# A change to a kernel

A Trainium2 kernel in Tile for eight cores. Each change is traced through the code before it is run; then its result is given, and at the end why.

## The inputs

From the reference program:

~~~python
kernel_name = 'mk_prb_d1_jaxref_r4_7d77a6'
~~~

The reference program's inputs, by name, type and shape, before any split over the cores:

~~~text
L0_attn_queries: bfloat16 [4, 1024, 256]
L0_attn_Wq: bfloat16 [256, 1024]
L0_attn_Wkv: bfloat16 [256, 2048]
L0_attn_Wout: bfloat16 [1024, 256]
L0_attn_bout: bfloat16 [256]
L0_ffn_w_gate: bfloat16 [704, 256]
L0_ffn_w_up: bfloat16 [704, 256]
L0_ffn_w_down: bfloat16 [256, 704]
~~~

## The kernel

This version passes the check below. Parts that the changes do not touch are left out, as marked.

~~~python
import numpy as np
from concourse import bass, mybir
from concourse.libnrt import (
    PhysicalAddress,
    get_dma_mask_from_physical,
    logical_to_physical_core_id,
)
from concourse.masks import make_identity
BF = mybir.dt.bfloat16
F32 = mybir.dt.float32
ALU = mybir.AluOpType
ACT = mybir.ActivationFunctionType
AX = mybir.AxisListType
ENG = mybir.EngineType
NTOK = 1024
HALF = 512
NP = 4
NKT = 8
RN22 = float(2.0**22)
SIXTH = float((1.0 + 2.0**-21) / 6.0)
GUARD_MID = float(127 << 23)
GUARD_DEV = float(96 << 23)
T0 = 17.5
def input_shard_spec():
    return {
        "L0_attn_queries": (("core_a", "core_b"), None, None),
        "L0_ffn_w_gate": (("core_a", "core_b", "hbm"), None),
        "L0_ffn_w_up": (("core_a", "core_b", "hbm"), None),
        "L0_ffn_w_down": (("core_a", "core_b", "hbm"), None),
    }
def _rope_tables():
    inv = 1.0 / 10000.0 ** (np.arange(0, 32, 2, dtype=np.float32) / np.float32(32))
    ang = np.arange(NTOK, dtype=np.float32)[:, None] * inv[None, :].astype(np.float32)
    cos, sin = np.cos(ang).astype(np.float32), np.sin(ang).astype(np.float32)
    c = np.ones((64, NTOK), np.float32)
    s = np.zeros((64, NTOK), np.float32)
    c[0:32:2], c[1:32:2] = cos.T, cos.T
    s[0:32:2], s[1:32:2] = -sin.T, sin.T
    tab = np.stack([np.concatenate([c, c]), np.concatenate([s, s])], axis=1)
    return tab
class Op:
    def __init__(self, eng, cost, fn, deps=(), bg=None, lat=0.2, ring=None):
        self.eng, self.cost, self.fn, self.deps, self.bg, self.lat, self.ring = eng, cost, fn, list(deps), bg, lat, ring
        self.costs = eng if isinstance(eng, dict) else {"DVE": cost, "ACT": cost - 0.1} if eng == "any" else {eng: cost}
        self.end = None
        self.after = []
        self.readers = []
class Planner:
    def __init__(self, t0, rings):
        self.t = {e: t0 for e in ("PE", "DVE", "ACT", "Pool", "SP")}
        self.rings = {k: [[] for _ in range(n)] for k, n in rings.items()}
        self.fill, self.smm, self.pend = [], [], []
    def add(self, *a, **k):
        op = Op(*a, **k)
        (self.smm if op.ring == "s" else self.fill if op.eng == "PE" else self.pend).append(op)
        return op
    def ready(self, op, eng):
        t = self.t[eng]
        for d in op.deps:
            if d.end is None:
                return None
            t = max(t, d.end + (d.lat if d.eng_used != eng or eng != "PE" else 0))
        if op.ring:
            for d in self.rings[op.ring][0]:
# ... lines 65 to 70 left out
    def emit(self, op, eng, start):
        if op.ring:
            r = self.rings[op.ring]
            r.pop(0)
            r.append(op.readers)
        op.eng_used = eng
        op.end = start + op.costs[eng]
        self.t[eng] = op.end
        op.fn(eng)
    def pick(self, eng):
        best = None
        bgs = None
        for op in self.pend:
            if eng not in op.costs:
                continue
            t = self.ready(op, eng)
            if t is None:
                continue
            if len(op.costs) > 1:
                t += 0.25 if eng == "ACT" else op.costs[eng] - min(op.costs.values())
            if op.bg is None:
                if best is None or t < best[0]:
                    best = (t, op)
            else:
                key = (max(t, self.t[eng] + 0.05), op.bg)
                if bgs is None or key < bgs[0]:
# ... lines 97 to 100 left out
    def pick_pe(self):
        c = None
        for i, op in enumerate(self.fill[: self.window]):
            t = self.ready(op, "PE")
            if t is not None and (c is None or t + self.skip * i < c[2]):
                c = (t, op, t + self.skip * i)
        if self.smm:
            t = self.ready(self.smm[0], "PE")
            if t is not None and (c is None or t <= c[0] + self.s_bias):
                return t, self.smm[0]
        return c and c[:2]
    def run(self):
        while self.fill or self.smm or self.pend:
            c = []
            p = self.pick_pe()
            if p:
                c.append((p[0], 1, "PE", p[1]))
            for i, e in enumerate(("DVE", "ACT", "Pool", "SP")):
                p = self.pick(e)
                if p:
                    c.append((p[0], 2 + i, e, p[1]))
            t, _, eng, op = min(c, key=lambda x: x[:2])
            if op.ring == "s":
                self.smm.remove(op)
                self.emit(op, eng, t + (0 if self.last_s else 0.2))
                self.last_s = True
            else:
                (self.fill if eng == "PE" else self.pend).remove(op)
                if eng == "PE":
                    self.last_s = False
                self.emit(op, eng, t)
def kernel(tc, ins, outs):
    nc = tc.nc
    x_in = ins["L0_attn_queries"]
    wq_in, wkv_in = ins["L0_attn_Wq"], ins["L0_attn_Wkv"]
    wo_in, bo_in = ins["L0_attn_Wout"], ins["L0_attn_bout"]
    wg_in, wu_in, wd_in = ins["L0_ffn_w_gate"], ins["L0_ffn_w_up"], ins["L0_ffn_w_down"]
    out = outs[0]
    groups = [list(range(8))]
    import ml_dtypes
    table = nc.inline_tensor(_rope_tables().astype(ml_dtypes.bfloat16), name="rope_table")
# ... lines 142 to 144 left out
    with ExitStack() as es:
        const = es.enter_context(tc.sbuf_pool(name="const", bufs=1))
# ... lines 147 to 151 left out
        dram = es.enter_context(tc.tile_pool(name="dram", bufs=1, space=bass.MemoryType.DRAM))
        psS = es.enter_context(tc.psum_pool(name="psS", bufs=3))
        psM = es.enter_context(tc.psum_pool(name="psM", bufs=2))
        xt = const.tile([128, 8, 256], BF, name="xt")
        wq = const.tile([128, 2, 512], BF, name="wq")
        wk = const.tile([128, 2, 512], BF, name="wk")
        wv = const.tile([128, 2, 512], BF, name="wv")
        tab = const.tile([128, 2, NTOK], BF, name="tab")
        wf = const.tile([128, 3, 176], BF, name="wf")
        bo = const.tile([128, 256], BF, name="bo")
        wo = const.tile([128, 2, 4, 256], BF, name="wo")
        def load_x(eng, t, n, sel):
            eng.dma_start(
                out=xt[:, t : t + n, :],
                in_=x_in[0, bass.ds(sel * HALF + (t % 4) * 128, n * 128), :].rearrange("(t p) d -> p t d", p=128),
            )
        wcols = lambda w, o: w[:, bass.ds(hh * 512 + o, 512)].rearrange("(c p) n -> p c n", p=128)
        with tc.manual_schedule(engines={ENG.SP, ENG.Activation}):
            load_x(nc.sync, 0, 2, oth)
# ... lines 171 to 173 left out
            load_x(nc.scalar, 4, 4, hh)
            nc.sync.dma_start(out=tab[:, :, 0:512], in_=table[:, :, bass.ds(oth * HALF, HALF)])
            nc.scalar.dma_start(out=wv[:], in_=wcols(wkv_in, 1024))
            nc.sync.dma_start(out=tab[:, :, 512:1024], in_=table[:, :, bass.ds(hh * HALF, HALF)])
            for i, w in enumerate((wg_in, wu_in, wd_in)):
                nc.sync.dma_start(out=wf[:, i, :], in_=w[:, :].flatten().rearrange("(p f) -> p f", p=128))
            nc.sync.dma_start(out=bo[:], in_=bo_in[None, :].broadcast_to((128, 256)))
            nc.sync.dma_start(out=wo[:, 0], in_=wo_in[bass.ds(hh * 512, 512), :].rearrange("(c p) n -> p c n", p=128))
            nc.sync.dma_start(out=wo[:, 1], in_=wo_in[bass.ds(oth * 512, 512), :].rearrange("(c p) n -> p c n", p=128))
            zeros = const.tile([128, 512], BF, name="zeros")
            nc.vector.memset(zeros[:], 0.0)
            eps = const.tile([128, 1], F32, name="eps")
            nc.vector.memset(eps[:], 1e-5)
            warm = const.tile([128, 1], F32, name="warm")
            nc.scalar.activation(out=warm[:], in_=eps[:], func=ACT.Sqrt)
        ident = const.tile([128, 128], BF, name="ident")
        make_identity(nc, ident[:])
        V = const.tile([128, NKT, 8, 65], BF, name="V")
        nc.gpsimd.memset(V[:, :, :, 64:65], 1.0)
        ones = const.tile([128, 1], BF, name="ones")
        nc.gpsimd.memset(ones[:], 1.0)
        wqs = const.tile([128, 2, 128], BF, name="wqs")
        wks = const.tile([128, 2, 128], BF, name="wks")
        def swap_cols(eng, dst, src):
            a, b_ = (t.rearrange("p c (n two) -> p c n two", two=2) for t in (src, dst))
            for j in range(2):
                eng.tensor_copy(out=b_[:, :, :, j], in_=a[:, :, :, 1 - j])
        swap_cols(nc.gpsimd, wks[:], wk[:, :, 0:128])
        swap_cols(nc.gpsimd, wqs[:], wq[:, :, 0:128])
        mv = const.tile([128, 8, 2], F32, name="mv")
        rstd = const.tile([128, 8], F32, name="rstd")
        nb = const.tile([128, 8], F32, name="nb")
        xn = const.tile([128, 8, 256], BF, name="xn")
        xnT = const.tile([128, 2, NTOK], BF, name="xnT")
        def ln_stats(ts):
            sts = []
            for t in ts:
                sts.append(small.tile([128, 6], F32, name=f"st{t % 4}"))
                nc.vector.bn_stats(out=sts[-1][:], in_=xt[:, t, :])
            for t, st in zip(ts, sts):
                nc.vector.bn_aggr(out=mv[:, t, :], in_=st[:])
        def ln_rstd(b, neg):
            bs = slice(b * 4, b * 4 + 4)
            sd = small.tile([128, 4], F32, name="sd")
            nc.scalar.activation(out=sd[:], in_=mv[:, bs, 1], func=ACT.Sqrt, bias=eps[:])
            nc.vector.reciprocal(out=rstd[:, bs], in_=sd[:])
            if neg:
                nc.vector.scalar_tensor_tensor(out=nb[:, bs], in0=mv[:, bs, 0], scalar=-1.0, in1=rstd[:, bs], op0=ALU.mult, op1=ALU.mult)
        def ln_xn(t, eng):
            if eng is nc.scalar:
                nc.scalar.activation(out=xn[:, t, :], in_=xt[:, t, :], func=ACT.Identity, scale=rstd[:, t : t + 1], bias=nb[:, t : t + 1])
            else:
                eng.tensor_scalar(
                    out=xn[:, t, :], in0=xt[:, t, :], scalar1=mv[:, t, 0:1], scalar2=rstd[:, t : t + 1],
                    op0=ALU.subtract, op1=ALU.mult,
                )
        def job_xT(tp, act):
            ps = psM.tile([128, 2, 2, 128], BF, name="m", tag="m")
            for i in range(2):
                for c in range(2):
                    nc.tensor.transpose(out=ps[:, c, i, :], in_=xn[:, tp * 2 + i, c * 128 : c * 128 + 128], identity=ident[:])
            (nc.scalar.copy if act else nc.vector.tensor_copy)(
                out=xnT[:, :, tp * 256 : tp * 256 + 256], in_=ps[:].rearrange("p c i q -> p c (i q)")
            )
        pl = Planner(T0, {"m": 2, "s": 3})
        pl.window, pl.s_bias, pl.skip, pl.last_s = 8, 0.1, 0.1, False
        add = pl.add
        E = {"DVE": nc.vector, "ACT": nc.scalar, "Pool": nc.gpsimd, "SP": nc.sync}
        def copy(eng, out, in_):
            (nc.scalar.copy if eng == "ACT" else nc.vector.tensor_copy)(out=out, in_=in_)
        def mtile(shape, dt):
            return psM.tile(shape, dt, name="m", tag="m")
        QT = const.tile([128, NP, NTOK], BF, name="QT")
        KT = const.tile([128, NP, NTOK], BF, name="KT")
        done = {}
        def proj(ps, w, sl):
            for c in range(2):
                nc.tensor.matmul(ps, lhsT=w[:, c, :], rhs=xnT[:, c, sl], start=c == 0, stop=c == 1)
        def qk0(name, w, ws, dst, qb, deps):
            sl = slice(qb * 512, qb * 512 + 512)
            d = {}
            def mm(i, m):
                def f(_):
                    d["ps", i] = mtile([128, 512], F32)
                    proj(d["ps", i][:], m, sl)
                return f
            def t1(_):
                d["t1"] = rope.tile([128, 512], BF, name="t1")
                nc.vector.tensor_tensor(out=d["t1"][:], in0=d["ps", 0][:], in1=tab[:, 0, sl], op=ALU.mult)
            def ev(eng):
                d["t2"] = rope.tile([128, 512], BF, name="t2")
                copy(eng, d["t2"][:], d["ps", 1][:])
            def t2(_):
                nc.vector.tensor_tensor(out=d["t2"][:], in0=d["t2"][:], in1=tab[:, 1, sl], op=ALU.mult)
            def ad(_):
                nc.vector.tensor_tensor(out=dst[:, 0, sl], in0=d["t1"][:], in1=d["t2"][:], op=ALU.add)
# ... lines 270 to 276 left out
        def qk(name, w, dst, p, qb, due):
            sl = slice(qb * 512, qb * 512 + 512)
            d = {}
            def mm(_):
                d["ps"] = mtile([128, 512], F32)
                proj(d["ps"][:], w[:, :, p * 128 : p * 128 + 128], sl)
            def ev(eng):
                d["raw"] = rope.tile([128, 512], BF, name="raw")
                copy(eng, d["raw"][:], d["ps"][:])
            def sw(_):
                d["sw"] = rope.tile([128, 512], BF, name="sw")
                r2, s2 = (t[:].rearrange("(n two) f -> n two f", two=2) for t in (d["raw"], d["sw"]))
                for j in range(2):
                    nc.sync.dma_start(out=s2[:, j, :], in_=r2[:, 1 - j, :])
            def t1(eng):
                E[eng].tensor_tensor(out=dst[:, p, sl], in0=d["raw"][:], in1=tab[:, 0, sl], op=ALU.mult)
            def t2(eng):
                E[eng].tensor_tensor(out=d["sw"][:], in0=d["sw"][:], in1=tab[:, 1, sl], op=ALU.mult)
            def ad(eng):
                E[eng].tensor_tensor(out=dst[:, p, sl], in0=dst[:, p, sl], in1=d["sw"][:], op=ALU.add)
# ... lines 297 to 306 left out
        def ringdep(k):
            return list(rings[k][0])
        def used(k, ops):
            rings[k] = rings[k][1:] + [ops]
        def v(kt):
            d = {}
            def mm(_):
                d["ps"] = mtile([128, 512], F32)
                for c in range(2):
                    nc.tensor.matmul(d["ps"][:], lhsT=xnT[:, c, kt * 128 : kt * 128 + 128], rhs=wv[:, c, :], start=c == 0, stop=c == 1)
            def ev(eng):
                copy(eng, V[:, kt, :, 0:64], d["ps"][:].rearrange("p (h d) -> p h d", d=64))
            a = add("PE", 0.5, mm, [xTop[kt // 2]], ring="m")
            a.readers = [add("any", 0.58, ev, [a])]
            done["V", kt] = a.readers[0]
        def xT(tp):
            d = {}
            def mm(_):
                d["ps"] = mtile([128, 2, 2, 128], BF)
                for i in range(2):
                    for c in range(2):
                        nc.tensor.transpose(out=d["ps"][:, c, i, :], in_=xn[:, tp * 2 + i, c * 128 : c * 128 + 128], identity=ident[:])
            def ev(eng):
                copy(eng, xnT[:, :, tp * 256 : tp * 256 + 256], d["ps"][:].rearrange("p c i q -> p c (i q)"))
            a = add("PE", 0.3, mm, [xnop[tp * 2], xnop[tp * 2 + 1]], ring="m")
            xTop[tp] = add("any", 0.4, ev, [a])
            a.readers = [xTop[tp]]
        def quant(src, dst, n, deps, due):
            nb_ = n // 16
            P = 128
# ... lines 337 to 339 left out
            def f1(_):
                d["am"] = small.tile([P, nb_], F32, name="q_am")
                nc.vector.tensor_reduce(out=d["am"][:], in_=blk(src()), axis=AX.X, op=ALU.max, apply_absolute_value=True)
            def f2(_):
                d["sc"] = small.tile([P, nb_], F32, name="q_sc")
                nc.vector.tensor_scalar(out=d["sc"][:], in0=d["am"][:], scalar1=SIXTH, scalar2=1e-12, op0=ALU.mult, op1=ALU.max)
            def f3(_):
                d["rs"] = small.tile([P, nb_], F32, name="q_rs")
                nc.vector.reciprocal(out=d["rs"][:], in_=d["sc"][:])
            def f4(eng):
                d["v"] = ffn.tile([P, n], F32, name="q_v")
                E[eng].tensor_tensor(out=blk(d["v"][:]), in0=blk(src()), in1=rsb(d["rs"]), op=ALU.mult)
            def f5(eng):
                d["c"] = ffn.tile([P, n], F32, name="q_c")
                if eng == "ACT":
                    nc.scalar.activation(out=d["c"][:], in_=d["v"][:], func=ACT.Abs)
                    return
                nc.vector.tensor_scalar(
                    out=d["c"][:].bitcast(mybir.dt.int32), in0=d["v"][:].bitcast(mybir.dt.int32), scalar1=0x7FFFFFFF,
                    scalar2=None, op0=ALU.bitwise_and,
                )
            def f6(_):
                nc.vector.tensor_scalar(out=d["c"][:], in0=d["c"][:], scalar1=1.0, scalar2=RN22, op0=ALU.max, op1=ALU.mult)
            def f7(_):
                nc.gpsimd.tensor_tensor(out=d["v"][:], in0=d["v"][:], in1=d["c"][:], op=ALU.add)
            def f8(_):
                nc.gpsimd.tensor_tensor(out=d["v"][:], in0=d["v"][:], in1=d["c"][:], op=ALU.subtract)
            def f9(eng):
                E[eng].tensor_tensor(out=blk(dst()), in0=blk(d["v"][:]), in1=rsb(d["sc"]), op=ALU.mult)
# ... lines 369 to 382 left out
        wqd = const.tile([128, 528], BF, name="wqd")
        wdr = dram.tile([3, 22528], BF, name="wdr")
        wrow = const.tile([88, 2, 256], BF, name="wrow")
        wdrow = const.tile([32, 768], BF, name="wdrow")
        nc.gpsimd.memset(wdrow[:, 704:768], 0.0)
        wmine = const.tile([128, 544], BF, name="wmine")
        wall = const.tile([128, 8, 544], BF, name="wall")
        def ffn_weights(deps, due):
            o = quant(lambda: wf[:].rearrange("p a b -> p (a b)"), lambda: wqd[:], 528, deps, due)
            d = {}
            def bounce(_):
                nc.sync.dma_start(out=wdr[:, :].rearrange("a (p f) -> p a f", p=128), in_=wqd[:].rearrange("p (a f) -> p a f", a=3))
                nc.sync.dma_start(out=wrow[:], in_=wdr[0:2, :].rearrange("a (p f) -> p a f", p=88))
                nc.sync.dma_start(out=wdrow[:, 0:704], in_=wdr[2, :].rearrange("(p f) -> p f", p=32))
            def mm(_):
                ps = d["ps"] = mtile([128, 1024], BF)
                for i in range(2):
                    for c in range(2):
                        o_ = (i * 2 + c) * 88
                        nc.tensor.transpose(out=ps[:, o_ : o_ + 88], in_=wrow[:, i, c * 128 : c * 128 + 128], identity=ident[0:88, 0:88])
                for c in range(6):
                    o_ = 352 + c * 32
                    nc.tensor.transpose(out=ps[:, o_ : o_ + 32], in_=wdrow[:, c * 128 : c * 128 + 128], identity=ident[0:32, 0:32])
            def ev(eng):
                copy(eng, wmine[:], d["ps"][:, 0:544])
            def send(_):
                with tc.collective(replica_groups=groups, shared_outs=[wall[:]], sems=1) as cc:
                    (recv,) = cc.sems
                    inc = cc.remote_dma_broadcast_einops(wall[:], wmine[:], remote_sem=recv, repeat="R p f -> S p R f")
                    cc.wait_inc(recv, inc, acquire=[wall[:]])
            o = add("SP", 0.3, bounce, [o], lat=5.5)
            done["wrow"] = o
            def finish():
                a = add("PE", 0.5, mm, [done["wrow"]], ring="m")
                e = add("any", 0.5, ev, [a])
                a.readers = [e]
                done["wall"] = add("Pool", 0.3, send, [e], lat=5.0)
            return finish
        blocks = [(p, 0, 512) for p in range(NP)] + [(p, 512, 256) for p in range(NP)] + [(p, 768, 256) for p in range(NP)]
        OTX = const.tile([128, NP * 512 + 32], BF, name="OTX")
        ORX = const.tile([128, NP * 512 + 32], BF, name="ORX")
        split = lambda t: t[:, 0 : NP * 512].rearrange("p (a q) -> p a q", a=NP)
        RC = [const.tile([128, 32], F32, name=f"RC{q}") for q in range(2)]
        OT = [split(OTX), const.tile([128, NP, 512], BF, name="OT1")]
        OR = split(ORX)
        PT, On, pvop, exps = {}, {}, {}, {"all": []}
        def scores(i):
# ... lines 430 to 432 left out
            for u in range(NKT // per):
                d = {}
                def mm(_, u=u, d=d):
                    s = d["s"] = psS.tile([128, 2, 512], F32, name="s")
                    for j in range(per):
                        kt = u * per + j
                        for h in range(2):
                            r = slice(h * 64, h * 64 + 64)
                            nc.tensor.matmul(
                                s[:, h, j * nq : j * nq + nq], lhsT=KT[r, p, kt * 128 : kt * 128 + 128], rhs=QT[r, p, q0 : q0 + nq],
                                start=True, stop=True, tile_position=(h * 64, 0),
                            )
                def ex(_, u=u, d=d):
                    if u == 0:
                        PT[blk] = ptp.tile([128, NKT, 2, 512], BF, name="PT")
                    nc.scalar.activation(out=PT[blk][:, u], in_=d["s"][:], func=ACT.Exp, scale=0.125)
                deps = [done["K", p, (u * per) // 4], done["Q", p, q0 // 512]]
                a = add("PE", 0.28, mm, deps, ring="s")
                e = add("ACT", 0.91, ex, [a] + (pvop[i - 2] if u == 0 and i >= 2 else []))
                a.readers = [e]
                e.after = exps["all"][-1:]
                exps["all"].append(e)
                exps[i, u] = e
        def pv_mm(ps, blk, h, qt, kt, start, stop):
            p, q0, nq = blk
            per = 512 // nq
            o = (kt % per) * nq + qt * 128
            nc.tensor.matmul(ps, lhsT=PT[blk][:, kt // per, h, o : o + 128], rhs=V[:, kt, 2 * p + h, :], start=start, stop=stop)
        def pv(i):
# ... lines 462 to 466 left out
            nops = []
            banks = [[0], [1]] if n == 4 else [[0, 1]]
            for heads in banks:
                nh = len(heads)
                d = {}
                groups_ = [(h, qt) for h in heads for qt in range(n)]
                def mm(_, g=0, d=d, groups_=groups_, heads=heads, nh=nh):
                    if g == 0:
                        d["ps"] = mtile([128, nh, n, 65], F32)
                    h, qt = groups_[g]
                    for kt in range(NKT):
                        pv_mm(d["ps"][:, h - heads[0], qt, :], blk, h, qt, kt, kt == 0, kt == NKT - 1)
                def nrm(_, d=d, heads=heads, nh=nh):
                    ps = d["ps"]
                    if blk not in On:
                        On[blk] = small.tile([128, 4, 128], BF, name="On")
                    rec = RC[qb][:].rearrange("p (a h t) -> p a h t", a=NP, h=2)[:, p, heads[0] : heads[0] + nh, o : o + n]
                    nc.vector.reciprocal(out=rec, in_=ps[:, :, :, 64])
                    nc.vector.tensor_tensor(
                        out=On[blk][:, 0:n, heads[0] * 64 : heads[0] * 64 + nh * 64].rearrange("p t (h d) -> p h t d", h=nh),
                        in0=ps[:, :, :, 0:64], in1=rec.unsqueeze(3).broadcast_to((128, nh, n, 64)), op=ALU.mult,
                    )
                first = None
                for g in range(4):
                    f = lambda e_, g=g, mm=mm: mm(e_, g)
                    deps = ([exps[i, u] for u in range(8 * nq // 512)] + [done["V", kt] for kt in range(NKT)]) if g == 0 else [last]
                    last = add("PE", 0.3, f, deps, ring="m" if g == 0 else None)
                    first = first or last
                    pvop[i].append(last)
                nop = add("DVE", 0.5, nrm, [last])
                first.readers = [nop]
                nops.append(nop)
            d2 = {}
            def tr(_):
                d2["ps"] = mtile([128, 512], BF)
                for qt in range(n):
                    nc.tensor.transpose(out=d2["ps"][:, qt * 128 : qt * 128 + 128], in_=On[blk][:, qt, :], identity=ident[:])
            def ev(eng):
                copy(eng, OT[qb][:, p, q0 % 512 : q0 % 512 + nq], d2["ps"][:, 0:nq])
            def finish():
                a = add("PE", 0.07 * n, tr, nops, ring="m")
                e = add("any", 0.1 + 0.07 * n, ev, [a])
                a.readers = [e]
                done["OT", i] = e
            return finish
        def exchange():
            def cp(_):
                nc.vector.tensor_copy(out=OTX[:, NP * 512 :], in_=RC[0][:])
            def send(_):
                with tc.collective(replica_groups=groups, shared_outs=[ORX[:]], sems=2) as cc:
                    recv, passed = cc.sems
                    met = cc.remote_sem_update_broadcast(passed).ins
                    for arm in tc.SwitchCoreId([ENG.Pool], n=512):
                        rank = arm.logical % 8
                        lp = arm.logical - rank + (rank ^ 1)
                        pd = logical_to_physical_core_id(lp, arm.node_id_4, trn_type="TRN2")
                        mask = get_dma_mask_from_physical(arm.pa.phys, pd)
                        pa = PhysicalAddress.from_phys(pd)
                        cc.remote_dma_fused([
                            bass.RemoteDMATransfer(
                                dma_engine_mask=mask, srcs=[OTX[:]],
                                dsts=[bass.Dst(ORX[:], rid=pa.rid, pnc=pa.pnc, write_sem=recv.sem)],
                                alu_op=bass.HOSTGEN_ALU_COPY,
                            )
                        ])
                    cc.wait_inc(recv, 16, acquire=[ORX[:]])
                    cc.wait_inc(passed, met.remote_sem_inc(), acquire=[ORX[:]])
            o = add("DVE", 0.1, cp, [done["OT", 3]])
            done["OR"] = add("Pool", 0.3, send, [o], lat=5.0)
        xq = const.tile([128, 4, 256], BF, name="xq")
        xqT = const.tile([128, 2, 512], BF, name="xqT")
        acc = const.tile([128, 4, 256], F32, name="acc")
        hq = [const.tile([128, 768], BF, name=f"hq{t}") for t in range(2)]
        for t in range(2):
            nc.gpsimd.memset(hq[t][:, 704:768], 0.0)
        hT = const.tile([128, 2, 6, 128], BF, name="hT")
        def xquant(tp, due):
            d = {}
            def f(i):
                def g(eng):
                    if i == 0:
                        d["x"] = ffn.tile([128, 2, 256], F32, name="xnf")
                    t = 4 + tp * 2 + i
                    if eng == "ACT":
                        nc.scalar.activation(out=d["x"][:, i, :], in_=xt[:, t, :], func=ACT.Identity, scale=rstd[:, t : t + 1], bias=nb[:, t : t + 1])
                        return
                    nc.vector.tensor_scalar(
                        out=d["x"][:, i, :], in0=xt[:, t, :], scalar1=mv[:, t, 0:1], scalar2=rstd[:, t : t + 1],
                        op0=ALU.subtract, op1=ALU.mult,
                    )
                return g
            def ac(i):
                def g(_):
                    t = tp * 2 + i
                    nc.gpsimd.tensor_tensor(out=acc[:, t, :], in0=xt[:, 4 + t, :], in1=bo[:], op=ALU.add)
                return g
            a0 = add("DVE", 0.33, f(0), [done["K", 0, 1]], bg=due)
# ... lines 564 to 568 left out
            d2 = {}
            def mm(_):
                d2["ps"] = mtile([128, 2, 2, 128], BF)
                for i in range(2):
                    for c in range(2):
                        nc.tensor.transpose(out=d2["ps"][:, c, i, :], in_=xq[:, tp * 2 + i, c * 128 : c * 128 + 128], identity=ident[:])
            def ev(eng):
                copy(eng, xqT[:, :, tp * 256 : tp * 256 + 256], d2["ps"][:].rearrange("p c i q -> p c (i q)"))
            def finish():
                a = add("PE", 0.3, mm, [o], ring="m")
                a.readers = [add("any", 0.4, ev, [a])]
                done["xqT", tp] = a.readers[0]
            return finish
        hf = {}
        def gu(t, j):
            d = {}
            def mm(name, off):
                def f(_):
                    ps = d[name] = mtile([128, 352], F32)
                    for c in range(2):
                        nc.tensor.matmul(
                            ps[:], lhsT=xqT[:, c, t * 128 : t * 128 + 128],
                            rhs=wall[:, j * 4 : j * 4 + 4, off + c * 88 : off + c * 88 + 88], start=c == 0, stop=c == 1,
                        )
                return f
            def th(_):
                d["th"] = ffn.tile([128, 352], F32, name="th")
                nc.scalar.activation(out=d["th"][:], in_=d["g"][:], func=ACT.Tanh, scale=0.5)
            def ha(_):
                d["ha"] = ffn.tile([128, 352], F32, name="ha")
                nc.vector.scalar_tensor_tensor(out=d["ha"][:], in0=d["th"][:], scalar=1.0, in1=d["g"][:], op0=ALU.add, op1=ALU.mult)
            def hm(_):
                if j == 0:
                    hf[t] = ffn.tile([128, 704], F32, name="hf")
                nc.vector.scalar_tensor_tensor(
                    out=hf[t][:, j * 352 : j * 352 + 352], in0=d["ha"][:], scalar=0.5, in1=d["u"][:], op0=ALU.mult, op1=ALU.mult
                )
            a = add("PE", 0.34, mm("g", 0), [done["wall"], done["xqT", t // 2]], ring="m")
            b_ = add("PE", 0.34, mm("u", 176), [a], ring="m")
            o1 = add("ACT", 0.36, th, [a])
            o2 = add("DVE", 0.44, ha, [o1])
            o3 = add("DVE", 0.44, hm, [o2, b_] + (ringdep("hf") if j == 0 else []))
            a.readers, b_.readers = [o2], [o3]
            done["hf", t, j] = o3
        rings["hf"] = [[]] * 2
        def hquant(t, due):
            done["hq", t] = quant(lambda: hf[t][:], lambda: hq[t % 2][:, 0:704], 704,
                                  [done["hf", t, 0], done["hf", t, 1]] + ([done["hT", t - 2]] if t >= 2 else []), due)
            used("hf", [done["hq", t]])
        def htr(t):
            d = {}
            def mm(_):
                d["ps"] = mtile([128, 6, 128], BF)
                for c in range(6):
                    nc.tensor.transpose(out=d["ps"][:, c, :], in_=hq[t % 2][:, c * 128 : c * 128 + 128], identity=ident[:])
            def ev(eng):
                copy(eng, hT[:, t % 2], d["ps"][:])
            a = add("PE", 0.45, mm, [done["hq", t]] + ([done["down", t - 2]] if t >= 2 else []), ring="m")
            a.readers = [add("any", 0.55, ev, [a])]
            done["hT", t] = a.readers[0]
        def down(t):
            d = {}
            def mm(_):
                ps = d["ps"] = mtile([128, 256], F32)
                for c in range(6):
                    nc.tensor.matmul(ps[:], lhsT=hT[:, t % 2, c, :], rhs=wall[:, :, 352 + c * 32 : 384 + c * 32], start=c == 0, stop=c == 5)
            def ad(_):
                nc.vector.tensor_tensor(out=acc[:, t, :], in0=d["ps"][:], in1=acc[:, t, :], op=ALU.add)
            a = add("PE", 0.75, mm, [done["hT", t]], ring="m")
            a.readers = [add("DVE", 0.34, ad, [a, done["acc0", t]])]
            done["down", t] = a.readers[0]
        fin = [const.tile([128, 512], BF, name="finA"), const.tile([128, 514], BF, name="finB")]
        every = [const.tile([128, 8, 512], BF, name="everyA"), const.tile([128, 8, 514], BF, name="everyB")]
        nc.gpsimd.memset(fin[1][:, 512:514], 0.0)
        osrc = [(1, OR, p) for p in range(NP)] + [(0, OT[1], p) for p in range(NP)]
        def out_mm(ps, t, ks):
            for k in ks:
                o, src, p = osrc[k]
                nc.tensor.matmul(ps, lhsT=src[:, p, t * 128 : t * 128 + 128], rhs=wo[:, o, p, :], start=k == 0, stop=k == 7)
        def outp(t):
            d = {}
            def mm(_):
                d["ps"] = mtile([128, 256], F32)
                out_mm(d["ps"][:], t, range(8))
            def ad(_):
                nc.vector.tensor_tensor(out=fin[t // 2][:, t % 2 * 256 : t % 2 * 256 + 256], in0=d["ps"][:], in1=acc[:, t, :], op=ALU.add)
            a = add("PE", 1.0, mm, [done["OR"], done["down", t]] + [done["OT", i] for i in range(4, 8)], ring="m")
            a.readers = [add("DVE", 0.34, ad, [a])]
            done["fin", t] = a.readers[0]
        def gather(b):
            with tc.collective(replica_groups=groups, shared_outs=[every[b][:]], sems=1) as cc:
                (recv,) = cc.sems
                inc = cc.remote_dma_broadcast_einops(every[b][:], fin[b][:], remote_sem=recv, repeat="R p f -> S p R f")
                cc.wait_inc(recv, inc, acquire=[every[b][:]])
        nc.gpsimd.memset(every[1][:], 0.0)
        def gather_root():
            with tc.collective(replica_groups=groups, shared_outs=[every[1][:]], sems=2) as cc:
                recv, passed = cc.sems
                met = cc.remote_sem_update_broadcast(passed).ins
                for arm in tc.SwitchCoreId([ENG.Pool], n=512):
                    rank = arm.logical % 8
                    tr = []
                    for r in range(8):
                        if r == rank:
                            continue
                        pd = logical_to_physical_core_id(arm.logical - rank + r, arm.node_id_4, trn_type="TRN2")
                        pa = PhysicalAddress.from_phys(pd)
                        cols = slice(512 if r else 0, 514)
                        tr.append(bass.RemoteDMATransfer(
                            dma_engine_mask=get_dma_mask_from_physical(arm.pa.phys, pd), srcs=[fin[1][:, cols]],
                            dsts=[bass.Dst(every[1][:, rank, cols], rid=pa.rid, pnc=pa.pnc, write_sem=recv.sem)],
                            alu_op=bass.HOSTGEN_ALU_COPY,
                        ))
                    for t in tr:
                        cc.remote_dma_fused([t])
                cc.wait_inc(recv, 3 * 16 + 4 * 8, acquire=[every[1][:]])
                cc.wait_inc(passed, met.remote_sem_inc(), acquire=[every[1][:]])
        o_view = out[:, :, :].rearrange("b (h f t p) d -> p f (b h) t d", h=2, f=2, p=128)
        def store(b):
            for r in range(8):
                eng = nc.scalar if (b and r % 2) else nc.sync
                eng.dma_start(out=o_view[:, b, r], in_=(fin[1][:, 0:512] if b and not r else every[b][:, r, 0:512]).rearrange("p (t d) -> p t d", d=256))
        def guard_flag():
            dev = const.tile([128, 2, 32], F32, name="dev")
            nc.vector.tensor_scalar(
                out=dev[:, 0, :], in0=ORX[:, NP * 512 :].bitcast(mybir.dt.int16), scalar1=GUARD_MID / 65536, scalar2=65536.0,
                op0=ALU.subtract, op1=ALU.mult,
            )
            nc.vector.tensor_scalar(
                out=dev[:, 1, :], in0=RC[1][:].bitcast(mybir.dt.int32), scalar1=GUARD_MID, scalar2=None, op0=ALU.subtract,
            )
            big = const.tile([128, 1], F32, name="big")
            nc.vector.tensor_reduce(out=big[:], in_=dev[:].rearrange("p a b -> p (a b)"), axis=AX.X, op=ALU.max, apply_absolute_value=True)
            nc.vector.tensor_scalar(out=fin[1][:, 512:513], in0=big[:], scalar1=GUARD_DEV, scalar2=None, op0=ALU.is_gt)
        def dummy():
            ps = psS.tile([128, 2, 512], F32, name="s")
            nc.tensor.matmul(ps[:, 0, :], lhsT=zeros[:, 0:128], rhs=zeros[:], start=True, stop=True)
        with tc.manual_schedule(engines={ENG.PE, ENG.DVE, ENG.Activation}):
            ln_stats(range(4))
            ln_rstd(0, True)
            ln_xn(0, nc.vector)
            ln_xn(1, nc.vector)
            ln_xn(2, nc.vector)
            ln_xn(3, nc.scalar)
            for i in range(12):
                dummy()
            job_xT(0, False)
            job_xT(1, False)
            xTop, xnop = {}, {}
            for tp in range(2):
                xTop[tp] = Op("DVE", 0, None)
                xTop[tp].end, xTop[tp].eng_used = T0, "DVE"
            st = [add("DVE", 0.83, lambda _, a=a: ln_stats((a, a + 1)), bg=-1) for a in (4, 6)]
            def sq(_):
                nonlocal_sd["sd"] = small.tile([128, 4], F32, name="sd")
                nc.scalar.activation(out=nonlocal_sd["sd"][:], in_=mv[:, 4:8, 1], func=ACT.Sqrt, bias=eps[:])
                nc.scalar.activation(out=warm[:], in_=eps[:], func=ACT.Exp)
            nonlocal_sd = {}
            o = add("ACT", 1.6, sq, st)
            o.lat = -1.0
            def rc(_):
                nc.vector.reciprocal(out=rstd[:, 4:8], in_=nonlocal_sd["sd"][:])
                nc.vector.scalar_tensor_tensor(out=nb[:, 4:8], in0=mv[:, 4:8, 0], scalar=-1.0, in1=rstd[:, 4:8], op0=ALU.mult, op1=ALU.mult)
            o = add("DVE", 0.3, rc, [o])
            for t in range(4, 8):
                xnop[t] = add("any", 0.38, lambda e_, t=t: ln_xn(t, E[e_]), [o], bg=-1)
            qk0("K", wk[:], wks[:], KT, 0, [xTop[0], xTop[1]])
            qk0("Q", wq[:], wqs[:], QT, 0, [xTop[0], xTop[1]])
            xT(2)
            xT(3)
            qk("K", wk[:], KT, 1, 0, 3)
            qk("Q", wq[:], QT, 1, 0, 3)
            qk0("K", wk[:], wks[:], KT, 1, [xTop[2], xTop[3]])
            scores(0)
            for kt in range(8):
                v(kt)
                if kt == 3:
                    qk("K", wk[:], KT, 1, 1, 5)
            qk("K", wk[:], KT, 2, 0, 6)
            qk("Q", wq[:], QT, 2, 0, 6)
            fin_w = ffn_weights([done["K", 0, 1]], 4)
            xq0 = xquant(0, 9)
            scores(1)
            f = pv(0)
            qk("K", wk[:], KT, 2, 1, 8)
            f()
            qk("K", wk[:], KT, 3, 0, 10)
            qk("Q", wq[:], QT, 3, 0, 10)
            fin_w()
            xq0()
            scores(2)
            f = pv(1)
            gu(0, 0)
            gu(0, 1)
            f()
            hquant(0, 13)
            qk("K", wk[:], KT, 3, 1, 12)
            qk("Q", wq[:], QT, 0, 1, 14)
            xq1 = xquant(1, 16)
            scores(3)
            f = pv(2)
            gu(1, 0)
            gu(1, 1)
            hquant(1, 16)
            f()
            htr(0)
            qk("Q", wq[:], QT, 1, 1, 16)
            scores(4)
            f = pv(3)
            down(0)
            xq1()
            f()
            exchange()
            gu(2, 0)
            gu(2, 1)
            hquant(2, 20)
            qk("Q", wq[:], QT, 2, 1, 18)
            scores(5)
            f = pv(4)
            htr(1)
            f()
            down(1)
            gu(3, 0)
            gu(3, 1)
            hquant(3, 23)
            qk("Q", wq[:], QT, 3, 1, 20)
            scores(6)
            f = pv(5)
            f()
            htr(2)
            down(2)
            scores(7)
            f = pv(6)
            f()
            htr(3)
            scores(8)
            f = pv(7)
            f()
            outp(0)
            outp(1)
            g0 = add("Pool", 0.3, lambda _: gather(0), [done["fin", 0], done["fin", 1]], lat=6)
            add("SP", 0.3, lambda _: store(0), [g0])
            down(3)
            scores(9)
            f = pv(8)
            f()
            scores(10)
            f = pv(9)
            f()
            scores(11)
            f = pv(10)
            f()
            pl.run()
            last = blocks[-1]
            po = psS.tile([128, 2, 512], F32, name="s")
            for i in range(2):
                out_mm(po[:, i, 0:256], 2 + i, range(7))
            pvt = mtile([128, 2, 2, 65], F32)
            for kt in range(NKT):
                for h in range(2):
                    for qt in range(2):
                        o = (kt % 2) * 256 + qt * 128
                        nc.tensor.matmul(
                            pvt[:, h, qt, :], lhsT=PT[last][:, kt // 2, h, o : o + 128], rhs=V[:, kt, 6 + h, :],
                            start=kt == 0 and h == 0 and qt == 0, stop=kt == NKT - 1, skip_group_check=True,
                        )
            ont = small.tile([128, 4, 128], BF, name="On")
            rec = RC[1][:].rearrange("p (a h t) -> p a h t", a=NP, h=2)[:, NP - 1, :, 2:4]
            nc.vector.reciprocal(out=rec, in_=pvt[:, :, :, 64])
            nc.vector.tensor_tensor(
                out=ont[:, 0:2, :].rearrange("p t (h d) -> p h t d", h=2), in0=pvt[:, :, :, 0:64],
                in1=rec.unsqueeze(3).broadcast_to((128, 2, 2, 64)), op=ALU.mult,
            )
            ptr = mtile([128, 512], BF)
            for qt in range(2):
                nc.tensor.transpose(out=ptr[:, qt * 128 : qt * 128 + 128], in_=ont[:, qt, :], identity=ident[:])
            nc.scalar.copy(out=OT[1][:, NP - 1, 256:512], in_=ptr[:, 0:256])
            guard_flag()
            for i in range(2):
                out_mm(po[:, i, 0:256], 2 + i, [7])
            nc.vector.tensor_tensor(
                out=fin[1][:, 0:512].rearrange("p (t d) -> p t d", d=256), in0=po[:, :, 0:256], in1=acc[:, 2:4, :], op=ALU.add
            )
        gather_root()
        store(1)
        bad = const.tile([128, 1], F32, name="bad")
        nc.vector.tensor_reduce(out=bad[:], in_=every[1][:, :, 512], axis=AX.X, op=ALU.add)
        nc.vector.tensor_tensor(out=bad[:], in0=bad[:], in1=fin[1][:, 512:513], op=ALU.add)
        bad16 = const.tile([128, 1], BF, name="bad16")
        nc.vector.tensor_copy(out=bad16[:], in_=bad[:])
        psb = psM.tile([1, 1], F32, name="m", tag="m")
        nc.tensor.matmul(psb[:], lhsT=bad16[:], rhs=ones[:], start=True, stop=True)
        cnt = const.tile([1, 1], mybir.dt.int32, name="cnt")
        nc.vector.tensor_copy(out=cnt[:], in_=psb[:])
        unsafe = nc.values_load(cnt[0:1, 0:1], min_val=0, max_val=1024)
        def slow_pair(p):
            cols = bass.ds(p * 128, 128)
            w3 = [w[:, :, 0:128] for w in (wq, wk, wv)]
            for i, src in enumerate((wq_in[:, cols], wkv_in[:, cols], wkv_in[:, bass.ds(p * 128 + 1024, 128)])):
                nc.sync.dma_start(out=w3[i], in_=src.rearrange("(c p) n -> p c n", p=128))
            wo3 = wo[:, 0, 0, :]
            nc.sync.dma_start(out=wo3, in_=wo_in[cols, :])
            for i, dst, halves in ((0, QT, (1,)), (1, KT, (0, 1))):
                ws = (wqs, wks)[i]
                swap_cols(nc.vector, ws[:], w3[i])
                for hf_ in halves:
                    sl = slice(hf_ * 512, hf_ * 512 + 512)
                    tt = []
                    for k, w in enumerate((w3[i], ws)):
                        ps = psM.tile([128, 512], F32, name="m", tag="m")
                        proj(ps[:], w, sl)
                        tt.append(rope.tile([128, 512], BF, name=f"t{k + 1}"))
                        nc.vector.tensor_tensor(out=tt[k][:], in0=ps[:], in1=tab[:, k, sl], op=ALU.mult)
                    nc.vector.tensor_tensor(out=dst[:, 0, sl], in0=tt[0][:], in1=tt[1][:], op=ALU.add)
            for g in range(2):
                ps = psM.tile([128, 4, 128], F32, name="m", tag="m")
                for k in range(4):
                    kt = g * 4 + k
                    for c in range(2):
                        nc.tensor.matmul(ps[:, k, :], lhsT=xnT[:, c, kt * 128 : kt * 128 + 128], rhs=w3[2][:, c, :], start=c == 0, stop=c == 1)
                nc.vector.tensor_copy(
                    out=V[:, g * 4 : g * 4 + 4, 0:2, 0:64], in_=ps[:].rearrange("p k (h d) -> p k h d", d=64)
                )
            for t in range(4):
                on = small.tile([128, 4, 128], BF, name="On")[:, 0, :]
                for h in range(2):
                    r = slice(h * 64, h * 64 + 64)
                    s = psS.tile([128, 2, 512], F32, name="s")
                    for k in range(2):
                        nc.tensor.matmul(
                            s[:, k, :], lhsT=QT[r, 0, 512 + t * 128 : 640 + t * 128], rhs=KT[r, 0, k * 512 : k * 512 + 512],
                            start=True, stop=True, tile_position=(h * 64, 0),
                        )
                    mx = small.tile([128, 1], F32, name="mx")
                    nc.vector.tensor_reduce(out=mx[:], in_=s[:].rearrange("p a b -> p (a b)"), axis=AX.X, op=ALU.max)
                    nc.vector.tensor_scalar(out=mx[:], in0=mx[:], scalar1=-0.125, scalar2=None, op0=ALU.mult)
                    pt = ptp.tile([128, NKT, 2, 512], BF, name="PT")
                    pr = pt[:, 0, :, :].rearrange("p a b -> p (a b)")
                    nc.scalar.activation(out=pr, in_=s[:].rearrange("p a b -> p (a b)"), func=ACT.Exp, scale=0.125, bias=mx[:])
                    ps = psM.tile([128, 1024], BF, name="m", tag="m")
                    for kt in range(NKT):
                        nc.tensor.transpose(out=ps[:, kt * 128 : kt * 128 + 128], in_=pr[:, kt * 128 : kt * 128 + 128], identity=ident[:])
                    pq = pt[:, 1, :, :].rearrange("p a b -> p (a b)")
                    nc.vector.tensor_copy(out=pq, in_=ps[:])
                    pv = psM.tile([128, 65], F32, name="m", tag="m")
                    for kt in range(NKT):
                        nc.tensor.matmul(pv[:], lhsT=pq[:, kt * 128 : kt * 128 + 128], rhs=V[:, kt, h, :], start=kt == 0, stop=kt == NKT - 1)
                    rc = small.tile([128, 1], F32, name="rc")
                    nc.vector.reciprocal(out=rc[:], in_=pv[:, 64:65])
                    nc.vector.tensor_scalar(out=on[:, r], in0=pv[:, 0:64], scalar1=rc[:], scalar2=None, op0=ALU.mult)
                ps = psM.tile([128, 128], BF, name="m", tag="m")
                nc.tensor.transpose(out=ps[:], in_=on, identity=ident[:])
                ot = OT[1][:, 0, t * 128 : t * 128 + 128]
                nc.vector.tensor_copy(out=ot, in_=ps[:])
                pf = psM.tile([128, 256], F32, name="m", tag="m")
                nc.tensor.matmul(pf[:], lhsT=ot, rhs=wo3, start=True, stop=True)
                nc.vector.tensor_tensor(out=acc[:, t, :], in0=pf[:], in1=acc[:, t, :], op=ALU.add)
        with tc.If(unsafe > 0):
            with tc.For_i(0, 2 * NP, 1) as p:
                slow_pair(p)
            for b in range(2):
                nc.vector.tensor_copy(out=fin[b][:, 0:512], in_=acc[:, 2 * b : 2 * b + 2, :].rearrange("p t d -> p (t d)"))
            for b in range(2):
                gather(b)
                store(b)
~~~

## The check

Each version is built for the chip and then run in the instruction-level simulator with its race detector on. The run must end, and the outputs must be finite and agree with the reference within bounds. A version can fail by a data race, a semaphore race, a deadlock, NaN or inf, wrong values, a read of memory that it has not written, or a refusal by the build. The simulator fills memory that was never written with NaN and refuses most reads of bytes that still belong to an earlier tile. Tile gives a tile its slot at its first write; tiles of one tag take their slots in the order in which the code first writes them, while other ready work may be reordered; a deadlock over slots is found when the kernel is built. The race detector takes semaphore waits and drains, with what follows from them, as order. Queue order serves between TensorE's matmuls and transposes, except in the row-tile case below; on another engine it does not order a compute instruction's write after an earlier compute instruction's read, whatever the distance. It also counts as data races, when nothing orders them, two engines on one PSUM bank and 32-partition quadrant, reads included; two matmuls from different row tiles of one tiling mode into one bank and quadrant; and two Pool instructions in which different Q7 cores both read or both write the same 16 partitions, the cores being counted from each operand's start partition. A wait on an engine's compute instruction covers its earlier compute instructions. Most reads of SBUF or PSUM bytes last written under another tensor's name are refused, padding included.

## Change 1, to the kernel above

~~~diff
--- before.py
+++ after.py
@@ -638,7 +638,7 @@
             a.readers = [add("DVE", 0.34, ad, [a, done["acc0", t]])]
             done["down", t] = a.readers[0]
         fin = [const.tile([128, 512], BF, name="finA"), const.tile([128, 514], BF, name="finB")]
-        every = [const.tile([128, 8, 512], BF, name="everyA"), const.tile([128, 8, 514], BF, name="everyB")]
+        every = [const.tile([128, 8, 512], BF, name="everyA"), const.tile([128, 8, 512], BF, name="everyB")]
         nc.gpsimd.memset(fin[1][:, 512:514], 0.0)
         osrc = [(1, OR, p) for p in range(NP)] + [(0, OT[1], p) for p in range(NP)]
         def out_mm(ps, t, ks):
@@ -658,31 +658,29 @@
         def gather(b):
             with tc.collective(replica_groups=groups, shared_outs=[every[b][:]], sems=1) as cc:
                 (recv,) = cc.sems
-                inc = cc.remote_dma_broadcast_einops(every[b][:], fin[b][:], remote_sem=recv, repeat="R p f -> S p R f")
+                inc = cc.remote_dma_broadcast_einops(every[b][:], fin[b][:, 0:512], remote_sem=recv, repeat="R p f -> S p R f")
                 cc.wait_inc(recv, inc, acquire=[every[b][:]])
-        nc.gpsimd.memset(every[1][:], 0.0)
+        eflag = const.tile([128, 8, 2], BF, name="eflag")
+        nc.gpsimd.memset(every[1][:, 1:8, :], 0.0)
         def gather_root():
-            with tc.collective(replica_groups=groups, shared_outs=[every[1][:]], sems=2) as cc:
-                recv, passed = cc.sems
-                met = cc.remote_sem_update_broadcast(passed).ins
+            with tc.collective(replica_groups=groups, shared_outs=[every[1][:], eflag[:]], sems=2) as cc:
+                recv, flags = cc.sems
+                inc = cc.remote_dma_broadcast_einops(eflag[:], fin[1][:, 512:514], remote_sem=flags, repeat="R p f -> S p R f")
                 for arm in tc.SwitchCoreId([ENG.Pool], n=512):
                     rank = arm.logical % 8
-                    tr = []
-                    for r in range(8):
-                        if r == rank:
-                            continue
-                        pd = logical_to_physical_core_id(arm.logical - rank + r, arm.node_id_4, trn_type="TRN2")
-                        pa = PhysicalAddress.from_phys(pd)
-                        cols = slice(512 if r else 0, 514)
-                        tr.append(bass.RemoteDMATransfer(
-                            dma_engine_mask=get_dma_mask_from_physical(arm.pa.phys, pd), srcs=[fin[1][:, cols]],
-                            dsts=[bass.Dst(every[1][:, rank, cols], rid=pa.rid, pnc=pa.pnc, write_sem=recv.sem)],
+                    if rank == 0:
+                        cc.wait_inc(recv, 3 * 16 + 4 * 8, acquire=[every[1][:]])
+                        continue
+                    pd = logical_to_physical_core_id(arm.logical - rank, arm.node_id_4, trn_type="TRN2")
+                    pa = PhysicalAddress.from_phys(pd)
+                    cc.remote_dma_fused([
+                        bass.RemoteDMATransfer(
+                            dma_engine_mask=get_dma_mask_from_physical(arm.pa.phys, pd), srcs=[fin[1][:, 0:512]],
+                            dsts=[bass.Dst(every[1][:, rank, :], rid=pa.rid, pnc=pa.pnc, write_sem=recv.sem)],
                             alu_op=bass.HOSTGEN_ALU_COPY,
-                        ))
-                    for t in tr:
-                        cc.remote_dma_fused([t])
-                cc.wait_inc(recv, 3 * 16 + 4 * 8, acquire=[every[1][:]])
-                cc.wait_inc(passed, met.remote_sem_inc(), acquire=[every[1][:]])
+                        )
+                    ])
+                cc.wait_inc(flags, inc, acquire=[eflag[:]])
         o_view = out[:, :, :].rearrange("b (h f t p) d -> p f (b h) t d", h=2, f=2, p=128)
         def store(b):
             for r in range(8):
@@ -822,7 +820,7 @@
             last = blocks[-1]
             po = psS.tile([128, 2, 512], F32, name="s")
             for i in range(2):
-                out_mm(po[:, i, 0:256], 2 + i, range(7))
+                out_mm(po[:, i, 0:256], 2 + i, range(6))
             pvt = mtile([128, 2, 2, 65], F32)
             for kt in range(NKT):
                 for h in range(2):
@@ -845,15 +843,14 @@
             nc.scalar.copy(out=OT[1][:, NP - 1, 256:512], in_=ptr[:, 0:256])
             guard_flag()
             for i in range(2):
-                out_mm(po[:, i, 0:256], 2 + i, [7])
+                out_mm(po[:, i, 0:256], 2 + i, [6, 7])
             nc.vector.tensor_tensor(
                 out=fin[1][:, 0:512].rearrange("p (t d) -> p t d", d=256), in0=po[:, :, 0:256], in1=acc[:, 2:4, :], op=ALU.add
             )
         gather_root()
         store(1)
         bad = const.tile([128, 1], F32, name="bad")
-        nc.vector.tensor_reduce(out=bad[:], in_=every[1][:, :, 512], axis=AX.X, op=ALU.add)
-        nc.vector.tensor_tensor(out=bad[:], in0=bad[:], in1=fin[1][:, 512:513], op=ALU.add)
+        nc.vector.tensor_reduce(out=bad[:], in_=eflag[:, :, 0], axis=AX.X, op=ALU.add)
         bad16 = const.tile([128, 1], BF, name="bad16")
         nc.vector.tensor_copy(out=bad16[:], in_=bad[:])
         psb = psM.tile([1, 1], F32, name="m", tag="m")
~~~

### Trace

1. Hunks in order.
 - `every[1]` shrinks from [128, 8, 514] to [128, 8, 512] BF.
 - `gather(b)` sends `fin[b][:, 0:512]`.
 - New `eflag` [128, 8, 2] BF. The Pool memset of `every[1]` covers slots 1 to 7 only.
 - `gather_root`: `passed` and its update go. A broadcast of `fin[1][:, 512:514]` into `eflag` counts on `flags`. Arms with rank 0 wait on `recv`; the other arms send [128, 512] to rank 0.
 - `po` matmuls: `range(7)` becomes `range(6)`, and `[7]` becomes `[6, 7]`.
 - `bad` is reduced from `eflag[:, :, 0]`; the add of the own flag goes.

2. Space. everyB took 8*514*2 = 8224 bytes per partition and takes 8192 now. `eflag` takes 8*2*2 = 32. The growth is zero apart from padding, so this closes.

3. `gather` shapes. For b=0 the source is `fin[0][:, 0:512]`, all of finA, into `everyA` [128, 8, 512]. For b=1 the source is 512 of finB's 514 columns and the destination is [128, 8, 512]. "R p f -> S p R f" gives f=512 on both sides. Without the slice the second would have had f=514 against 512, so the slice matches the smaller tile.

4. Is slot 0 of `every[1]` read unwritten? The memset starts at slot 1. On the fast path `store(1)` takes `fin[1][:, 0:512] if b and not r else every[b][:, r, 0:512]`, so r=0 reads fin and r=1..7 read written slots. On ranks 1 to 7 those hold the zeros; on rank 0, sender data. The reduction that read column 512 of all eight slots now reads `eflag`. On the slow path `gather(1)` writes all eight slots first, and `store(1)` again skips slot 0. The `store` line closes this.

5. Who writes `eflag`? It has no memset. The reduction reads element 0 of slots 0 to 7, so the broadcast must include the sender's own slot. `gather(0)` uses the same call, and `store(0)` then reads `every[0][:, r]` for every r, the core's own among them, with no other writer of `everyA`. The call therefore fills the own slot too. The wait `cc.wait_inc(flags, inc, acquire=[eflag[:]])` stands outside the switch, so every core passes it before the reduce. The own flag comes in through its slot, which accounts for the deleted `tensor_tensor` add; adding it again would have counted it twice.

6. The source of the flag: `fin[1][:, 512:514]` is written by the Pool memset (both columns) and by the last line of `guard_flag` (column 512). Both precede the collective in the code and overlap its source, so Tile orders them. Column 513 holds 0.0. A run is 4 bytes per partition. The Trainium skill says transfers under 512 B are handled by read-modify-write, as a condition for line rate, and eight senders' 4-byte slots lie side by side in `eflag`. Could a neighbour's flag be lost? The page's warning on lost updates concerns accumulating DMAs, and these are plain copies to distinct elements. The former code's ranks likewise sent 4-byte runs (columns 512 to 513) to nonzero ranks, though 1028 bytes apart. In a simulator that applies copies by byte, distinct bytes do not collide.

7. The count on `recv`. Formerly each core got seven transfers and waited for 3*16 + 4*8 = 80. The masks come from the sender's and the receiver's physical ids. Rank 0 still gets exactly one transfer from each of ranks 1 to 7, with the same pair of ids, so its sum is still 80. Ranks 1 to 7 get none and execute no wait on `recv`. First arm (rank 0): wait 80. Middle arm (rank 4): one send into slot 4, shape [128, 512] on both sides. Last (rank 7): slot 7. The destination columns match the 512-wide tile. The sum is reached, so rank 0 does not hang.

8. A wait inside an arm: `cc.wait_inc(recv, ...)` is traced in arms 0, 8, ..., 504 of n=512. If the wait carried a running total, later arms would ask for 160 and up, but eight cores with logical ids 0 to 7 enter the first arm only for rank 0. The helper's internals are not printed. The wait runs on Pool, the engine the switch names. Rank 0's arm holds no send, and nothing of this collective after it on that queue is owed to a peer: its flag broadcast is issued earlier. Senders do not wait for rank 0 beyond the ready signals of the collective. No cycle appears.

9. What did `passed` guard? Each core told all others that it had entered, and nobody left before all had. Now each core leaves only after `flags` has all eight increments, and each peer's broadcast is issued inside its own collective. Leaving therefore still implies that all eight have entered. The wait removed goes with the increment removed; neither is left alone. `sems=2` still matches the two unpacked names.

10. On ranks 1 to 7, is the memset of slots 1 to 7 ordered before `store(1)`? The acquire of `every[1]` lies in an arm not taken there. The memset is a Pool instruction before the collective that shares `every[1][:]`, and the store is traced after that collective and overlaps the memset's bytes. A wait on it or on a later Pool compute instruction covers it. On rank 0 the store follows the acquire in the taken arm, after the 80 increments.

11. `fin[1]` after the sends: the fast path only reads it. The slow path rewrites columns 0:512 after `unsafe`, with the sends traced as reads of those bytes, so Tile holds the write.

12. `po` groups. `po` is [128, 2, 512] F32: i=0 and i=1 lie in separate 2 KiB banks. k=0 starts each group and k=7 stops it; k=6 moves behind the transposes. The Trainium skill says a matmul's `first_mm` clears its own bank only, so `pvt` and `ptr`, in psM banks, leave po's bits alone. osrc[6] is `OT[1]` pair 2, written by the evacuation that `pl.run()` emits. Eight terms are summed in the same order.

13. The reduce has BF input and F32 output, axis X over eight strided elements: legal on VectorE, with no low-precision accumulation.

14. Weighing: no fault is established. The riskiest access is the read of `every[1]` by `store(1)`, whose wait sits in one arm only; the rank-0 line `cc.wait_inc(recv, 3 * 16 + 4 * 8, ...)` closes it where remote data arrive, and the memset where none do. What remains is the unseen handling of a wait within an arm. The forecast is a pass.

Verdict before the run: it passes the check (chance of passing: 66 in 100).

### Result

The version passed the check.

## Why change 1 passed

A near version read memory that it had not written, or went out of bounds:

~~~text
concourse.bass_interp.WorkerFailure: Worker process crashed during simulation: 2 (exit code 1), 5 (exit code 1), 6 (exit code 1), 8 (exit code 1)
Worker 2 raised RuntimeError: Attempt to read data for sbuf tensor everyB_203 (id: 48) accessed memory that's uninitialized
(The other workers' errors are in this exception's `raised`, and on stderr.)
~~~

From that version to this one:

~~~diff
--- before.py
+++ after.py
@@ -662,4 +662,5 @@
                 cc.wait_inc(recv, inc, acquire=[every[b][:]])
         eflag = const.tile([128, 8, 2], BF, name="eflag")
+        nc.gpsimd.memset(every[1][:, 1:8, :], 0.0)
         def gather_root():
             with tc.collective(replica_groups=groups, shared_outs=[every[1][:], eflag[:]], sems=2) as cc:
~~~

The easiest place to break is `store(1)`. It stands outside the core switch, so every core reads `every[1][:, r, 0:512]` for r = 1 to 7. Peers send those blocks to rank 0 only, so on ranks 1 to 7 no peer writes them on this path. The line that keeps this right is `nc.gpsimd.memset(every[1][:, 1:8, :], 0.0)`.

The near version differs by that line alone, and worker 2 was refused: data of `everyB_203` "accessed memory that's uninitialized". The message names no instruction; before the `If`, `store(1)` is the only printed reader of `every[1]`. The rule is the check's: most reads of bytes never written are refused, as here.

Slot 0 needs no memset, since `store` takes `fin[1][:, 0:512] if b and not r`. On rank 0 the seven pushes make `3 * 16 + 4 * 8` = 80. By default `wait_inc` only announces a count and holds no engine, and a reader after the join waits for the largest count over the arms, with the other arms padded up to it; so `store(1)` is ordered on every core. `eflag` is filled by all eight senders, each adding 2, and its acquire orders the reduction.

On a chip. No chip run of this version is shown, and a pass in the simulator leaves that open.

The trace in hindsight. The forecast was right. Step 4 decided it: on ranks 1 to 7 only the memset fills slots 1 to 7.

Step 8, "The wait runs on Pool", is false: by default `wait_inc` executes nothing. Step 9, "each core leaves only after `flags` has all eight increments", is false: the declaration holds no engine, and the count is 8 × 2 = 16; `eflag`'s readers and the kernel's end wait. For the same reason its "nobody left before all had" and "Leaving therefore still implies that all eight have entered" do not follow from the waits on `passed` and `flags`: the former wait on `passed` held later accesses of `every[1]` and the kernel's end, not the leaving. Step 5's "every core passes it before the reduce" holds only in that the reduce itself waits, as a reader of `eflag`. Step 14, "whose wait sits in one arm only", is false: after the join, `store(1)` waits for the largest count on every core, the other arms being padded to 80. So step 7's "execute no wait on `recv`" misleads in the same way.

The doubt in steps 8 and 14 about a wait inside an arm is settled by the behaviour of `wait_inc` described above and by the pass.

To carry over. When a broadcast is cut down to sends to one core while a load or store after the switch still runs on all cores, check on each other rank which line writes every slot that is read.
